# A change to a kernel

A Trainium2 kernel in raw Bass. Each change is traced through the code before it is run; then its result is given, and at the end why.

## The inputs

From the reference program:

~~~python
kernel_name = 'mk_pixart_seq_d4_seqx_r8_1f26ae'
~~~

The reference program's inputs, by name, type and shape:

~~~text
x: float32 [4, 256, 128]
cond_1024: float32 [4, 128]
ctx_1024: float32 [4, 1601, 128]
L0_xcond_ln_gamma: float32 [128]
L0_xcond_ln_beta: float32 [128]
L0_xcond_Wq: float32 [128, 128]
L0_xcond_Wk: float32 [128, 128]
L0_xcond_Wv: float32 [128, 128]
L0_xcond_router_W: float32 [384, 3]
L0_xcond_router_b: float32 [3]
L0_xcond_e_w1: float32 [3, 384, 256]
L0_xcond_e_b1: float32 [3, 256]
L0_xcond_e_w2: float32 [3, 256, 128]
L0_xcond_e_b2: float32 [3, 128]
L0_xcond_gate_w1: float32 [384, 128]
L0_xcond_gate_b1: float32 [128]
L0_xcond_gate_w2: float32 [128, 128]
L0_xcond_gate_b2: float32 [128]
L0_xcond_out_w: float32 [128, 128]
L0_xcond_out_b: float32 [128]
L1_xcond_ln1_g: float32 [128]
L1_xcond_ln1_b: float32 [128]
L1_xcond_aff1_w: float32 [128, 256]
L1_xcond_aff1_b: float32 [256]
L1_xcond_ln2_g: float32 [128]
L1_xcond_ln2_b: float32 [128]
L1_xcond_aff2_w: float32 [128, 256]
L1_xcond_aff2_b: float32 [256]
L1_xcond_sa_qw: float32 [128, 128]
L1_xcond_sa_qb: float32 [128]
L1_xcond_sa_kw: float32 [128, 128]
L1_xcond_sa_kb: float32 [128]
L1_xcond_sa_vw: float32 [128, 128]
L1_xcond_sa_vb: float32 [128]
L1_xcond_sa_ow: float32 [128, 128]
L1_xcond_sa_ob: float32 [128]
L1_xcond_ca_qw: float32 [128, 128]
L1_xcond_ca_qb: float32 [128]
L1_xcond_ca_kw: float32 [128, 128]
L1_xcond_ca_kb: float32 [128]
L1_xcond_ca_vw: float32 [128, 128]
L1_xcond_ca_vb: float32 [128]
L1_xcond_ca_ow: float32 [128, 128]
L1_xcond_ca_ob: float32 [128]
L1_xcond_ffn_w1: float32 [128, 512]
L1_xcond_ffn_b1: float32 [512]
L1_xcond_ffn_w2: float32 [512, 128]
L1_xcond_ffn_b2: float32 [128]
L2_xcond_ln1_w: float32 [256, 128]
L2_xcond_ln1_b: float32 [256]
L2_xcond_ln2_w: float32 [256, 128]
L2_xcond_ln2_b: float32 [256]
L2_xcond_ln3_w: float32 [256, 128]
L2_xcond_ln3_b: float32 [256]
L2_xcond_qkv_w: float32 [384, 128]
L2_xcond_sa_out_w: float32 [128, 128]
L2_xcond_q_w: float32 [128, 128]
L2_xcond_k_w: float32 [128, 128]
L2_xcond_v_w: float32 [128, 128]
L2_xcond_ca_out_w: float32 [128, 128]
L2_xcond_ffn_w1: float32 [512, 128]
L2_xcond_ffn_b1: float32 [512]
L2_xcond_ffn_w2: float32 [128, 512]
L2_xcond_ffn_b2: float32 [128]
L3_xcond_w_ada: float32 [128, 1152]
L3_xcond_b_ada: float32 [1152]
L3_xcond_w_qkv: float32 [128, 384]
L3_xcond_b_qkv: float32 [384]
L3_xcond_w_so: float32 [128, 128]
L3_xcond_b_so: float32 [128]
L3_xcond_w_q: float32 [128, 128]
L3_xcond_b_q: float32 [128]
L3_xcond_w_kv: float32 [128, 256]
L3_xcond_b_kv: float32 [256]
L3_xcond_w_co: float32 [128, 128]
L3_xcond_b_co: float32 [128]
L3_xcond_w_m1: float32 [128, 1024]
L3_xcond_b_m1: float32 [1024]
L3_xcond_w_m2: float32 [512, 128]
L3_xcond_b_m2: float32 [128]
~~~

## The kernel

This version passes the check below. Parts that the changes do not touch are left out, as marked.

~~~python
import numpy as np
import concourse.bass as bass
from concourse import mybir
F32 = mybir.dt.float32
BF16 = mybir.dt.bfloat16
ALU = mybir.AluOpType
ACT = mybir.ActivationFunctionType
AX = mybir.AxisListType
P = 128
D = 128
HEADS, HD = 16, 8
GROUP = 4
GROUPS = HEADS // GROUP
BATCHES, TOK, CTX = 4, 256, 1601
PAIR = 2
N = PAIR * TOK
CTX_TILES = -(-CTX // P)
SHIFT, WIN = 32, 64
TOPK = 16
# ... lines 20 to 24 left out
SCALE = float(np.float32(1.0) / np.sqrt(np.float32(HD)))
LOW = -3.0e38
BY_DIM = np.array([(h, d) for d in range(HD) for h in range(HEADS)])
BY_GROUP = np.array([(GROUP * g + j, d) for g in range(GROUPS) for d in range(HD) for j in range(GROUP)])
# ... lines 29 to 65 left out
class SemaphoreSet:
    def __init__(self, nc, name, n):
        self.sems = [nc.alloc_semaphore(f"{name}{i}") for i in range(n)]
        self.range = range(self.sems[0].num, self.sems[0].num + n)
        self.used = 0
    def take(self, n=1):
        got = self.sems[self.used:self.used + n]
        self.used += n
        return got[0] if n == 1 else got
def build_program(nc, x_in, ctx_in, cond_in, weights_in, modw_in, bias_in, const_in, rope_in, out, last_stage=99):
# ... lines 76 to 80 left out
    ident = sb("ident", [P, P])
# ... lines 82 to 88 left out
    tmp_a = sb("tmp_a", [P, N])
# ... lines 90 to 96 left out
    k_room = sb("k_room", [P, 3 * GROUP * CTX], BF16)
    values = sb("values", [P, PAIR * CTX_TILES, VROW])
    attn_tok = sb("attn_tok", [P, PAIR, 2, D])
    attn = sb("attn", [P, N])
    heads_out = sb("heads_out", [P, TOK])
# ... lines 102 to 104 left out
    neg_parts = sb("neg_parts", [P, 2, 2, 3, GROUP], BF16)
    neg_rows = [sb(f"neg_rows{i}", [24, P], BF16) for i in range(2)]
    sums_inv = sb("sums_inv", [P, 2, GROUP])
    shared = sb("shared", [P, 9920])
    slots = [k_room[:, i * GROUP * CTX:(i + 1) * GROUP * CTX] for i in range(3)]
    slots.append(shared[:, 9920 - GROUP * CTX // 2:9920].bitcast(BF16))
    k_stack = [v.rearrange("p (j n) -> p j n", j=GROUP) for v in slots]
    k_tokens = k_room[:, 0:HEADS * N].rearrange("p (h n) -> p h n", h=HEADS)
    def part(first, shape):
        size = int(np.prod(shape))
        v = shared[:, first:first + size]
# ... lines 116 to 127 left out
    probs = [part(1024 * i, [GROUP, TOK]) for i in range(4)]
# ... lines 129 to 131 left out
    v0 = part(PAIR * CTX, [PAIR * CTX_TILES, D])
    probs0 = [part(PAIR * CTX + PAIR * CTX_TILES * D + TOK * i, [TOK]) for i in range(3)]
    neg_row0 = shared[0:1, 7424:7424 + N]
    untaken = [part(CTX * i, [CTX]) for i in range(2)]
    weight_e = [part(CTX * (2 + i), [CTX]) for i in range(2)]
    probs_t = [part(4 * CTX + CTX_TILES * P * i, [CTX_TILES, P]) for i in range(2)]
    best = sb("best", [P, 2, TOPK + 1])
    ps = nc.alloc_psum_tensor("ps", [P, 8, 512], F32)
# ... lines 140 to 142 left out
    def bias(name, i=0):
# ... lines 144 to 155 left out
    def tile_rows(t):
        return min(P, CTX - t * P)
    def load_constants():
        s, other = semaphores()
        loaded, cond_loaded, filled, silu_done, mod_ready, biased, step = [s.take() for _ in range(7)]
        with nc.Block() as block:
            @block.sync
            def _(sp):
# ... lines 164 to 167 left out
                sp.dma_start(ident[:, :], const_in[:, 0:P]).then_inc(loaded, 16)
# ... lines 169 to 182 left out
            def _(dve):
# ... lines 184 to 186 left out
                dve.tensor_copy(ident16[:, :], ident[:, :])
# ... lines 188 to 211 left out
    def load_pair(pair):
        s, other = semaphores()
        loaded, copied, made = s.take(), s.take(), s.take()
        with nc.Block() as block:
# ... lines 216 to 223 left out
            def _(dve):
# ... lines 225 to 228 left out
                for i, name in enumerate(("1aff1", "1aff2")):
                    for b in range(PAIR):
                        dve.tensor_scalar(lnw[:, i, b, 0:1], modc(name, b, 0), bias(f"1g{i + 1}"), None, ALU.mult)
                        dve.scalar_tensor_tensor(lnw[:, i, b, 1:2], modc(name, b, 0), bias(f"1b{i + 1}"),
# ... lines 233 to 255 left out
    def layer_norm(eps, affine):
# ... lines 257 to 259 left out
        with nc.Block() as block:
# ... lines 261 to 269 left out
            def _(act):
                act.wait_ge(centred, 1)
                act.activation(tmp_b[:, :], tmp_a[:, :], ACT.Square).then_inc(squared, 1)
                act.wait_ge(var_ready, 1)
                act.wait_ge(mean_ready, 1)
                act.activation(tmp_b[:, :], var, ACT.Sqrt, bias=eps_col[eps]).then_inc(root_done, 1)
            @block.vector
            def _(dve):
                dve.wait_ge(mean_ready, 1)
                dve.tensor_tensor(tmp_a[:, :], x[:, :], mean, ALU.subtract).then_inc(centred, 1)
# ... lines 280 to 283 left out
                dve.tensor_tensor(tmp_a[:, :], tmp_a[:, :], tmp_b[:, :], ALU.mult).then_inc(scaled, 1)
                dve.wait_ge(scaled, 1)
                for b in range(PAIR):
                    scale, shift = affine(b)
                    dve.tensor_scalar(normed[:, b * TOK:(b + 1) * TOK], tmp_a[:, b * TOK:(b + 1) * TOK],
                                      scale, shift, ALU.mult, ALU.add).then_inc(done, 1)
    def dense(jobs):
        s, other = semaphores()
        product_ready, emptied = s.take(), s.take()
        with nc.Block() as block:
# ... lines 294 to 297 left out
            def _(pe):
                for i, (terms, dst, func, b) in enumerate(jobs):
                    if i >= 4:
                        pe.wait_ge(emptied, i - 3)
                    for k, (lhs, rhs) in enumerate(terms):
# ... lines 303 to 305 left out
            def _(act):
                for i, (terms, dst, func, b) in enumerate(jobs):
                    act.wait_ge(product_ready, i + 1)
                    act.activation(dst, ps[:, i % 4, 0:dst.shape[1]], func, bias=b).then_inc(emptied, 1)
    def add_to_x(terms, b_col, gate=None):
        s, other = semaphores()
        product_ready, gated, added = s.take(), s.take(), s.take()
        with nc.Block() as block:
# ... lines 314 to 317 left out
            def _(pe):
                for k, (lhs, rhs) in enumerate(terms):
# ... lines 320 to 322 left out
            def _(dve):
# ... lines 324 to 331 left out
                for b in range(PAIR):
                    cols = slice(b * TOK, (b + 1) * TOK)
                    dve.tensor_scalar(tmp_a[:, cols], ps[:, 0, cols], b_col, gate(b), ALU.add, ALU.mult) \
                        .then_inc(gated, 1)
                dve.wait_ge(gated, PAIR)
                dve.tensor_tensor(x[:, :], tmp_a[:, :], x[:, :], ALU.add).then_inc(added, 1)
    def project_heads(split_jobs, value_jobs, w_v, rope=False, load_rope=False, fourth_slot=False):
        s, other = semaphores()
        (proj_ready, exact_done, hi_done, rest_done, mid_done, lo_done, turned, rotated, v_ready, v_done,
         rope_loaded, filled) = [s.take() for _ in range(12)]
        with nc.Block() as block:
# ... lines 343 to 354 left out
            def _(pe):
                v_next = 0
                def value_group(i):
                    if i >= 2:
                        pe.wait_ge(v_done, i - 1)
                    for k, (src, tile) in enumerate(value_jobs[i]):
                        mm = pe.matmul(ps[0:src.shape[1], 4 + i % 2, k * D:(k + 1) * D], src, w_v, start=True, stop=True)
                    mm.then_inc(v_ready, 1)
                for c, (src, wk, wr, b, cos, sin, dst) in enumerate(split_jobs):
# ... lines 364 to 380 left out
            def _(act):
                v_next = 0
                def value_group(i):
                    act.wait_ge(v_ready, i + 1)
                    jobs = value_jobs[i]
                    rows, tile = jobs[0][0].shape[1], jobs[0][1]
                    dst = values[0:rows, tile:tile + len(jobs), 0:HEADS * VH] \
                        .rearrange("p t (h c) -> p t h c", c=VH)[:, :, :, 0:HD]
                    src = ps[0:rows, 4 + i % 2, 0:len(jobs) * D].rearrange("p (t h d) -> p t h d", t=len(jobs), d=HD)
                    for k in range(len(jobs)):
                        mm = act.copy(dst[:, k], src[:, k])
                    mm.then_inc(v_done, 1)
                for c, (src, wk, wr, b, cos, sin, dst) in enumerate(split_jobs):
                    n = src.shape[1]
                    if rope:
                        act.wait_ge(rotated, c + 1)
                        act.copy(dst[:, 0, :], split_f[:, c % 2, 0:n]).then_inc(hi_done, 1)
                    else:
                        act.wait_ge(proj_ready, c + 1)
                        if c >= 2:
                            act.wait_ge(rest_done, c - 1)
                        act.activation(split_f[:, c % 2, 0:n], ps[:, c % 2, 0:n], ACT.Identity, bias=b) \
                            .then_inc(exact_done, 1)
                        act.activation(dst[:, 0, :], ps[:, c % 2, 0:n], ACT.Identity, bias=b).then_inc(exact_done, 1)
# ... lines 405 to 411 left out
            def _(dve):
                if load_rope:
                    dve.wait_ge(rope_loaded, 16)
                for c, (src, wk, wr, b, cos, sin, dst) in enumerate(split_jobs):
# ... lines 416 to 426 left out
                    dve.tensor_tensor(rest, exact, dst[:, 0, :], ALU.subtract).then_inc(rest_done, 1)
                    dve.wait_ge(rest_done, c + 1)
# ... lines 429 to 442 left out
    def load_keys(sp, u, ring, terms, copies):
        b, g, slot = u // GROUPS, u % GROUPS, u % ring
        for i in range(3):
            sp.dma_start(k_stack[slot][8 * i:8 * i + 8, :, :],
                         k_parts[32 * g:32 * g + 32, i, b * CTX:(b + 1) * CTX]).then_inc(terms[slot], 16)
        sp.wait_ge(terms[slot], 48 * (u // ring + 1))
        for j in (1, 2):
            sp.dma_start(k_stack[slot][24 * j:24 * j + 24, :, :], k_stack[slot][0:24, :, :]) \
                .then_inc(copies[slot], 16)
    HALF = (CTX + 1) // 2
    def attention(kind, v_bias):
        s, other = semaphores()
        cross = kind == "cross"
        tiles = CTX_TILES if cross else 2
        units = PAIR * GROUPS
        steps = units * tiles
# ... lines 459 to 461 left out
        (st_ready, exp_done, pv_done, a_ready, max_done, small, neg_ready, neg_turned, rows_ready,
         o_copied, o_turned, normalised, all_turned, inverted, cleared) = [s.take() for _ in range(15)]
        chunks = {"cross": 16, "self": 2, "window": 1}[kind]
        smalls = 4 if cross else 3
        keys_of = tile_rows if cross else (lambda t: P)
        a_at = [round(chunks * t / tiles) for t in range(tiles + 1)]
        def key(rows, u, j, at, n):
            b, g = u // GROUPS, u % GROUPS
            if cross:
                return k_stack[u % 4][0:rows, j, at:at + n]
            return k_tokens[0:rows, 4 * g + j, b * TOK + at:b * TOK + at + n]
        def query(rows, u, j, at, n):
            b, g = u // GROUPS, u % GROUPS
            return q_stack[0:rows, 4 * g + j, b * TOK + at:b * TOK + at + n]
        with nc.Block() as block:
            @block.sync
            def _(sp):
                sp.sem_clear(other)
                def rows_out(u):
                    b, g = u // GROUPS, u % GROUPS
                    sp.wait_ge(rows_ready, u + 1)
                    for qt in range(2):
                        sp.dma_start(q_stack[96:99, 4 * g:4 * g + 4, b * TOK + qt * P:b * TOK + (qt + 1) * P],
                                     neg_rows[u % 2][12 * qt:12 * qt + 12, :]).then_inc(neg_loaded[u % 2], 16)
                if cross:
# ... lines 487 to 491 left out
                    for u in range(1, units):
                        rows_out(u)
                        if u + 3 < units:
                            sp.wait_ge(st_ready, 2 * tiles * u)
                            load_keys(sp, u + 3, 4, k_terms, k_copies)
                else:
                    load_token_keys(sp, k_terms[0], q_loaded)
                    for u in range(units):
                        rows_out(u)
            @block.tensor
            def _(pe):
                def phase_a(u, c):
# ... lines 504 to 509 left out
                    if cross:
                        r, half = c // 2, c % 2
                        j, qt = r // 2, r % 2
                        for col in range(0, HALF - half, 512):
                            width = min(512, HALF - half - col)
                            mm = pe.matmul(ps[:, bank + col // 512, 0:width], query(SCORE_ROWS, u, j, qt * P, P),
                                           key(SCORE_ROWS, u, j, half * HALF + col, width), start=True, stop=True)
                    elif kind == "self":
                        for i in range(4):
                            j, qt = (4 * c + i) // 2, i % 2
                            mm = pe.matmul(ps[:, bank + i // 2, (i % 2) * TOK:(i % 2 + 1) * TOK],
                                           query(SCORE_ROWS, u, j, qt * P, P), key(SCORE_ROWS, u, j, 0, TOK),
                                           start=True, stop=True)
                    else:
                        for r in range(8):
                            j, qt = r // 2, r % 2
                            for h in range(2):
                                at = qt * P + h * WIN
# ... lines 528 to 538 left out
                def scores_t(n):
# ... lines 540 to 542 left out
                    rows = keys_of(t)
                    for hp in range(2):
                        if n >= 1:
                            pe.wait_ge(exp_done, 2 * n - 1 + hp)
                        for i in range(2):
# ... lines 548 to 554 left out
                            else:
                                mm = pe.matmul(ps[0:rows, 4 + hp, i * TOK:(i + 1) * TOK],
                                               key(MAX_ROWS, u, j, t * P, rows), query(MAX_ROWS, u, j, 0, TOK),
                                               start=True, stop=True)
                        mm.then_inc(st_ready, 1)
                def weighted(n):
                    u, t = n // tiles, n % tiles
                    b, g = u // GROUPS, u % GROUPS
                    rows = keys_of(t)
                    pe.wait_ge(exp_done, 2 * (n + 1))
                    if t == 0 and u >= 1:
                        pe.wait_ge(normalised, u)
                    for j in range(4):
                        lhs = values[0:rows, b * tiles + t, (4 * g + j) * VH:(4 * g + j) * VH + 32]
                        if kind == "window":
                            mm = pe.matmul(ps[32 * j:32 * j + 32, 6, t * P:(t + 1) * P], lhs,
                                           probs[n % 4][:, j, 0:P], start=True, stop=True)
                        else:
                            mm = pe.matmul(ps[32 * j:32 * j + 32, 6, 0:TOK], lhs, probs[n % 4][0:rows, j, :],
                                           start=(t == 0), stop=(t == tiles - 1))
                    mm.then_inc(pv_done, 1)
                def turn_heads(u):
                    pe.wait_ge(o_copied, u + 1)
                    for qt in range(2):
                        mm = pe.transpose(ps[:, 6, TOK + qt * P:TOK + (qt + 1) * P], heads_out[:, qt * P:(qt + 1) * P],
                                          ident[:, :])
                    mm.then_inc(o_turned, 1)
# ... lines 582 to 584 left out
                for u in range(2 if cross else units):
# ... lines 586 to 589 left out
                if not cross:
                    turn_maxima(units - 1)
                for n in range(steps + 2):
# ... lines 593 to 595 left out
                    if n > tiles and n % tiles == 2 % tiles:
                        turn_heads((n - 2) // tiles - 1)
                    if cross and n < steps:
                        if u + 2 < units:
                            for c in range(a_at[t], a_at[t + 1]):
                                phase_a(u + 2, c)
                        if t == 1 and u + 1 < units:
                            turn_maxima(u + 1)
                    if n >= 2:
                        weighted(n - 2)
                turn_heads(units - 1)
                pe.wait_ge(normalised, units)
                for i in range(2 * PAIR):
                    mm = pe.transpose(ps[:, 0, i * P:(i + 1) * P], attn_tok[:, i // 2, i % 2, :], ident[:, :])
                mm.then_inc(all_turned, 1)
            @block.vector
            def _(dve):
# ... lines 613 to 642 left out
                    dve.wait_ge(small, k + 1)
                    dve.scalar_tensor_tensor(rest, m, -1.0, parts[:, :, 0, :], ALU.mult, ALU.subtract) \
                        .then_inc(small, 1)
                    dve.wait_ge(small, k + 2)
                    dve.tensor_copy(parts[:, :, 1, :], rest).then_inc(small, 1)
                    dve.wait_ge(small, k + 3)
                    dve.tensor_tensor(parts[:, :, 2, :], rest, parts[:, :, 1, :], ALU.subtract).then_inc(neg_ready, 1)
                def heads_to_tokens(u):
                    b, g = u // GROUPS, u % GROUPS
                    dve.wait_ge(o_turned, u + 1)
                    got = ps[:, 6, TOK:2 * TOK].rearrange("p (t j c) -> p t j c", t=2, j=GROUP)
                    dve.reciprocal(sums_inv[:, :, :], got[:, :, :, HD]).then_inc(inverted, 1)
                    dve.wait_ge(inverted, u + 1)
                    dst = attn_tok[:, b, :, 32 * g:32 * g + 32].rearrange("p t (j d) -> p t j d", j=GROUP)
                    inv = sums_inv[:, :, :].unsqueeze(3).to_broadcast([P, 2, GROUP, HD])
                    dve.tensor_tensor(dst, got[:, :, :, 0:HD], inv, ALU.mult).then_inc(normalised, 1)
                if kind == "window":
                    for i in range(4):
                        dve.memset(probs[i][:, :, 0:P], 0.0).then_inc(cleared, 1)
                if cross:
                    maxima_of(0)
                    maxima_of(1)
                    for u in range(units):
                        if u + 2 < units:
                            maxima_of(u + 2, u - 1 if u >= 1 else None)
                        elif u >= 1:
                            heads_to_tokens(u - 1)
                    heads_to_tokens(units - 1)
                else:
                    for u in range(units):
                        maxima_of(u)
                    for u in range(units):
                        heads_to_tokens(u)
            @block.scalar
            def _(act):
                def rows_of_maxima(u):
                    act.wait_ge(neg_turned, u + 1)
                    if u >= 2:
                        act.wait_ge(neg_loaded[u % 2], 32 * (u // 2))
                    act.copy(neg_rows[u % 2][:, :], ps[0:24, 7, 0:P // 2].bitcast(BF16)).then_inc(rows_ready, 1)
                def copy_heads(u):
                    act.wait_ge(pv_done, (u + 1) * tiles)
                    if u >= 1:
                        act.wait_ge(o_turned, u)
                    act.copy(heads_out[:, :], ps[:, 6, 0:TOK]).then_inc(o_copied, 1)
                if kind == "window":
                    act.wait_ge(cleared, 4)
                for u in range(1 if cross else units):
                    rows_of_maxima(u)
                for n in range(steps):
                    u, t = n // tiles, n % tiles
                    rows = keys_of(t)
                    if n >= 4:
                        act.wait_ge(pv_done, n - 3)
                    for hp in range(2):
                        act.wait_ge(st_ready, 2 * n + hp + 1)
                        if kind == "window":
                            for h in range(2):
                                half = slice(h * WIN, (h + 1) * WIN)
                                src = ps[half, 4 + hp, 0:2 * WIN].rearrange("p (j q) -> p j q", j=2)
                                e = act.activation(probs[n % 4][half, 2 * hp:2 * hp + 2, half], src,
                                                   ACT.Exp, scale=SCALE)
                        else:
                            src = ps[0:rows, 4 + hp, :].rearrange("p (j q) -> p j q", j=2)
                            e = act.activation(probs[n % 4][0:rows, 2 * hp:2 * hp + 2, :], src,
                                               ACT.Exp, scale=SCALE)
                        e.then_inc(exp_done, 1)
                    if t == 1 and u >= 1:
                        copy_heads(u - 1)
                    if cross and t == 1 and u + 1 < units:
                        rows_of_maxima(u + 1)
                copy_heads(units - 1)
                act.wait_ge(all_turned, 1)
                b_ap = 0.0 if v_bias is None else v_bias
                act.activation(attn[:, :], ps[:, 0, :], ACT.Identity, bias=b_ap).then_inc(o_copied, 1)
    def top_attention(v_bias):
        s, other = semaphores()
        q_loaded = s.take()
        k_terms, k_copies = s.take(3), s.take(3)
        (s_ready, top8, taken8, top16, taken16, e_done, rest_done, weight_done, t_ready, t_copied,
# ... lines 723 to 730 stand in the diff
            def _(sp):
                sp.sem_clear(other)
                load_keys(sp, 0, 3, k_terms, k_copies)
                load_queries(sp, q_loaded)
                for u in range(1, units):
                    if u >= 3:
                        sp.wait_ge(s_ready, 8 * (u - 2))
                    load_keys(sp, u, 3, k_terms, k_copies)
            @block.tensor
            def _(pe):
                def score_tile(i):
                    u, r = i // 8, i % 8
                    b, g, slot, j, qt = u // GROUPS, u % GROUPS, u % 3, r // 2, r % 2
                    if r == 0:
                        pe.wait_ge(k_copies[slot], 32 * (u // 3 + 1))
                    if i >= 1:
                        pe.wait_ge(e_done, i)
                    for col in range(0, CTX, 512):
                        width = min(512, CTX - col)
                        mm = pe.matmul(ps[:, col // 512, 0:width],
                                       q_stack[0:SCORE_ROWS, 4 * g + j, b * TOK + qt * P:b * TOK + (qt + 1) * P],
                                       k_stack[slot][0:SCORE_ROWS, j, col:col + width], start=True, stop=True)
# ... lines 753 to 774 stand in the diff
                        mm = pe.matmul(ps[32 * j:32 * j + 32, 6, qt * P:(qt + 1) * P],
                                       values[0:rows, b * CTX_TILES + t, h * VH:h * VH + 32],
                                       probs_t[i % 2][0:rows, t, :], start=(t == 0), stop=(t == CTX_TILES - 1))
                    mm.then_inc(pv_done, 1)
# ... lines 779 to 797 stand in the diff
                mm.then_inc(all_turned, 1)
            @block.vector
            def _(dve):
# ... lines 801 to 807 stand in the diff
                    inv = sums_inv[:, :, :].unsqueeze(3).to_broadcast([P, 2, GROUP, HD])
                    dve.tensor_tensor(dst, got[:, :, :, 0:HD], inv, ALU.mult).then_inc(normalised, 1)
                for i in range(total):
                    top, left = best[:, i % 2, :], untaken[i % 2]
                    dve.wait_ge(s_ready, i + 1)
                    if i >= 2:
                        dve.wait_ge(e_done, i - 1)
                        dve.wait_ge(rest_done, i - 1)
                    dve.max(top[:, 0:8], scores).then_inc(top8, 1)
                    if i >= 2:
                        dve.wait_ge(weight_done, i - 1)
                    dve.wait_ge(top8, i + 1)
                    dve.tensor_scalar(top[:, TOPK:TOPK + 1], top[:, 0:1], -SCALE, None, ALU.mult)
                    dve.match_replace(left, top[:, 0:8], scores, LOW).then_inc(taken8, 1)
                    dve.wait_ge(taken8, i + 1)
# ... lines 823 to 843 stand in the diff
                        act.wait_ge(o_turned, u)
                    act.copy(heads_out[:, :], ps[:, 6, 0:TOK]).then_inc(o_copied, 1)
                for i in range(total + 1):
                    if i < total:
# ... lines 848 to 865 stand in the diff
            def _(pool):
                for i in range(total):
                    pool.wait_ge(rest_done, i + 1)
                    pool.wait_ge(e_done, i + 1)
                    pool.tensor_tensor(weight_e[i % 2], weight_e[i % 2], untaken[i % 2], ALU.subtract) \
                        .then_inc(weight_done, 1)
    def project_prototypes():
        jobs = [([(w("0q"), normed[:, :])], tmp_a[:, :])]
        flat = ctx[:, :, :].rearrange("p b n -> p (b n)")
        k_flat = k0.rearrange("p b n -> p (b n)")
        for c in range(0, PAIR * CTX, 512):
            n = min(512, PAIR * CTX - c)
            jobs.append(([(w("0k"), flat[:, c:c + n])], k_flat[:, c:c + n]))
        for b in range(PAIR):
            for t in range(CTX_TILES):
                rows = tile_rows(t)
                jobs.append(([(ctx[:, b, t * P:t * P + rows], w("0v"))], v0[0:rows, b * CTX_TILES + t, :]))
        s, other = semaphores()
        product_ready, act_emptied, dve_emptied = s.take(), s.take(), s.take()
        with nc.Block() as block:
            @block.sync
            def _(sp):
                sp.sem_clear(other)
            @block.tensor
            def _(pe):
                for i, (terms, dst) in enumerate(jobs):
                    if i >= 4:
                        pe.wait_ge(act_emptied if i % 2 == 0 else dve_emptied, (i - 4) // 2 + 1)
                    lhs, rhs = terms[0]
                    pe.matmul(ps[0:dst.shape[0], i % 4, 0:dst.shape[1]], lhs, rhs, start=True, stop=True) \
                        .then_inc(product_ready, 1)
            @block.scalar
            def _(act):
                for i, (terms, dst) in enumerate(jobs):
                    if i % 2 == 0:
                        act.wait_ge(product_ready, i + 1)
                        act.copy(dst, ps[0:dst.shape[0], i % 4, 0:dst.shape[1]]).then_inc(act_emptied, 1)
            @block.vector
            def _(dve):
                for i, (terms, dst) in enumerate(jobs):
                    if i % 2 == 1:
                        dve.wait_ge(product_ready, i + 1)
                        dve.tensor_copy(dst, ps[0:dst.shape[0], i % 4, 0:dst.shape[1]]).then_inc(dve_emptied, 1)
    def prototype_attention():
        s, other = semaphores()
        (a_ready, max_done, neg_ready, neg_turned, row_ready, st_ready, exp_done, pv_done, batch_done, inverted,
         scaled) = [s.take() for _ in range(11)]
        scale0 = float(D) ** -0.5
        tiles = CTX_TILES
        with nc.Block() as block:
            @block.sync
            def _(sp):
                sp.sem_clear(other)
            @block.tensor
            def _(pe):
                for b in range(PAIR):
                    for r in range(4):
                        n = b * 4 + r
                        qt, half = r // 2, r % 2
                        bank = 2 * (n % 2)
                        if n >= 2:
                            pe.wait_ge(max_done, n - 1)
                        for col in range(0, HALF - half, 512):
                            width = min(512, HALF - half - col)
                            mm = pe.matmul(ps[:, bank + col // 512, 0:width],
                                           tmp_a[:, b * TOK + qt * P:b * TOK + (qt + 1) * P],
                                           k0[:, b, half * HALF + col:half * HALF + col + width], start=True, stop=True)
                        mm.then_inc(a_ready, 1)
                pe.wait_ge(neg_ready, 1)
                for i in range(4):
                    mm = pe.transpose(ps[0:1, 4, i * P:(i + 1) * P], max8[:, i:i + 1], ident[:, :])
                mm.then_inc(neg_turned, 1)
                pe.wait_ge(row_ready, 1)
                for n in range(PAIR * tiles + 1):
                    if n < PAIR * tiles:
                        b, t = n // tiles, n % tiles
                        rows = tile_rows(t)
                        if n >= 2:
                            pe.wait_ge(exp_done, n - 1)
                        st = ps[0:rows, n % 2, 0:TOK]
                        pe.matmul(st, k0[:, b, t * P:t * P + rows], tmp_a[:, b * TOK:(b + 1) * TOK],
                                  start=True, stop=False)
                        pe.matmul(st, ones[0:1, 0:rows], neg_row0[:, b * TOK:(b + 1) * TOK],
                                  start=False, stop=True).then_inc(st_ready, 1)
                    if n >= 1:
                        m = n - 1
                        b, t = m // tiles, m % tiles
                        rows = tile_rows(t)
                        pe.wait_ge(exp_done, n)
                        pe.matmul(ps[:, 4 + 2 * b, 0:TOK], v0[0:rows, m, :], probs0[m % 3][0:rows, :],
                                  start=(t == 0), stop=(t == tiles - 1))
                        pe.matmul(ps[:, 5 + 2 * b, 0:TOK], ones[0:rows, :], probs0[m % 3][0:rows, :],
                                  start=(t == 0), stop=(t == tiles - 1)).then_inc(pv_done, 1)
            @block.vector
            def _(dve):
# ... lines 961 to 972 left out
                for b in range(PAIR):
                    cols = slice(b * TOK, (b + 1) * TOK)
                    dve.wait_ge(pv_done, (b + 1) * tiles)
# ... lines 976 to 980 left out
            def _(act):
                for n in range(PAIR * tiles):
                    rows = tile_rows(n % tiles)
                    act.wait_ge(st_ready, n + 1)
                    if n >= 3:
                        act.wait_ge(pv_done, n - 2)
                    act.activation(probs0[n % 3][0:rows, :], ps[0:rows, n % 2, 0:TOK], ACT.Exp, scale=scale0) \
                        .then_inc(exp_done, 1)
    def route():
# ... lines 990 to 992 left out
        with nc.Block() as block:
# ... lines 994 to 1004 left out
            def _(dve):
# ... lines 1006 to 1012 left out
                dve.tensor_tensor(tmp_a[:, :], router_p[:, 0, :], router_p[:, 1, :], ALU.max).then_inc(step, 1)
                dve.wait_ge(step, 1)
                dve.tensor_tensor(tmp_a[:, :], tmp_a[:, :], router_p[:, 2, :], ALU.max).then_inc(step, 1)
                dve.wait_ge(step, 2)
                for e in range(3):
                    dve.tensor_tensor(router_p[:, e, :], router_p[:, e, :], tmp_a[:, :], ALU.subtract).then_inc(step, 1)
# ... lines 1019 to 1023 left out
                dve.reciprocal(tmp_a[:, :], tmp_b[:, :]).then_inc(step, 1)
                dve.wait_ge(step, 8)
                for e in range(3):
                    dve.tensor_tensor(router_p[:, e, :], router_p[:, e, :], tmp_a[:, :], ALU.mult).then_inc(step, 1)
            @block.scalar
            def _(act):
                for e in range(3):
                    act.wait_ge(step, 3 + e)
                    act.activation(router_p[:, e, :], router_p[:, e, :], ACT.Exp).then_inc(exp_done, 1)
    def hidden_of_experts():
        s, other = semaphores()
        product_ready, emptied = s.take(), s.take()
        with nc.Block() as block:
# ... lines 1037 to 1040 left out
            def _(pe):
                for i in range(7):
                    if i >= 4:
                        pe.wait_ge(emptied, 2 * (i - 3))
                    for k, rhs in enumerate((normed[:, :], attn[:, :])):
# ... lines 1046 to 1049 left out
            def _(act):
                for i in range(7):
                    act.wait_ge(product_ready, i + 1)
                    for b in range(PAIR):
                        cols = slice(b * TOK, (b + 1) * TOK)
                        col = modc("0gate1", b) if i == 6 else modc("0e1", b, i)
                        act.activation(hidden[:, i, cols], ps[:, i % 4, cols], ACT.Silu, bias=col).then_inc(emptied, 1)
    def mix_experts():
        s, other = semaphores()
        product_ready, gate_done, weighed, mixed, out_ready, gated, added = [s.take() for _ in range(7)]
        with nc.Block() as block:
# ... lines 1061 to 1064 left out
            def _(pe):
# ... lines 1066 to 1071 left out
                pe.matmul(ps[:, 4, :], w("0out"), tmp_a[:, :], start=True, stop=True).then_inc(out_ready, 1)
            @block.scalar
            def _(act):
                act.wait_ge(product_ready, 4)
                act.activation(tmp_b[:, :], ps[:, 3, :], ACT.Sigmoid, bias=bias("0gate2")).then_inc(gate_done, 1)
            @block.vector
            def _(dve):
                for e in range(3):
                    dve.wait_ge(product_ready, e + 1)
                    dst = tmp_a[:, :] if e == 0 else router_p[:, e, :]
                    dve.scalar_tensor_tensor(dst, ps[:, e, :], bias("0e2", e), router_p[:, e, :], ALU.add, ALU.mult) \
                        .then_inc(weighed, 1)
                for e in (1, 2):
# ... lines 1085 to 1087 left out
                    dve.tensor_tensor(tmp_a[:, :], tmp_a[:, :], router_p[:, e, :], ALU.add).then_inc(mixed, 1)
                dve.wait_ge(out_ready, 1)
                dve.wait_ge(gate_done, 1)
                dve.scalar_tensor_tensor(tmp_b[:, :], ps[:, 4, :], bias("0out"), tmp_b[:, :], ALU.add, ALU.mult) \
# ... lines 1092 to 1094 left out
    def swiglu():
        s, other = semaphores()
        product_ready, silu_done, multiplied = s.take(), s.take(), s.take()
        with nc.Block() as block:
# ... lines 1099 to 1113 left out
            def _(act):
                for c in range(4):
                    act.wait_ge(product_ready, 2 * c + 1)
                    act.activation(hidden[:, c, :], ps[:, (2 * c) % 4, :], ACT.Silu, bias=bias("3f1", c)) \
                        .then_inc(silu_done, 1)
            @block.vector
            def _(dve):
                for c in range(4):
                    dve.wait_ge(product_ready, 2 * c + 2)
                    dve.wait_ge(silu_done, c + 1)
                    dve.scalar_tensor_tensor(hidden[:, c, :], ps[:, (2 * c + 1) % 4, :], bias("3f1", 4 + c),
                                             hidden[:, c, :], ALU.add, ALU.mult).then_inc(multiplied, 1)
    ctx_flat = ctx[:, :, :].rearrange("p b n -> p (b n)")
    def self_jobs(src, layer, rope=False):
        jobs = []
        for n, dst in (("sq", q_parts[:, :, :]), ("sk", k_parts[:, :, 0:N])):
# ... lines 1130 to 1134 left out
            else:
                jobs.append((src, w(f"{layer}{n}"), None, bias(f"{layer}{n}"), None, None, dst))
        values_ = [[(src[:, i * P:(i + 1) * P], i) for i in range(4)]]
        return jobs, values_
    def cross_jobs(src, layer, rope=False):
# ... lines 1140 to 1142 left out
        else:
            jobs = [(src, w(f"{layer}cq"), None, bias(f"{layer}cq"), None, None, q_parts[:, :, :])]
        for b in range(PAIR):
            for c in range(0, CTX, 512):
# ... lines 1147 to 1151 left out
                else:
                    jobs.append((ctx[:, b, c:c + n], w(f"{layer}ck"), None, bias(f"{layer}ck"), None, None, dst))
        groups = []
        for b in range(PAIR):
            for first in range(0, CTX_TILES, 4):
                groups.append([(ctx[:, b, t * P:t * P + tile_rows(t)], b * CTX_TILES + t)
                               for t in range(first, min(first + 4, CTX_TILES))])
# ... lines 1159 to 1164 left out
    with nc.Fori(0, BATCHES // PAIR) as pair:
        first_turn = turn[0]
        load_pair(pair)
        layer_norm(1e-5, lambda b: (bias("0g"), bias("0b")))
# ... lines 1169 to 1173 left out
        if last_stage >= 1:
            layer_norm(1e-5, lambda b: (lnw[:, 0, b, 0:1], lnw[:, 0, b, 1:2]))
            project_heads(*self_jobs(normed[:, :], 1), w("1sv"))
            attention("self", bias("1sv"))
            add_to_x([(w("1so"), attn[:, :])], bias("1so"))
        if last_stage >= 2:
            project_heads(*cross_jobs(x[:, :], 1), w("1cv"), fourth_slot=True)
            attention("cross", bias("1cv"))
            add_to_x([(w("1co"), attn[:, :])], bias("1co"))
        if last_stage >= 3:
            layer_norm(1e-5, lambda b: (lnw[:, 1, b, 0:1], lnw[:, 1, b, 1:2]))
            dense([([(w("1f1", i), normed[:, :])], hidden[:, i, :], ACT.Gelu, bias("1f1", i)) for i in range(4)])
            add_to_x([(w("1f2", i), hidden[:, i, :]) for i in range(4)], bias("1f2"))
# ... lines 1187 to 1191 left out
        if last_stage >= 5:
# ... lines 1193 to 1197 left out
            dense([([(w("2f1", i), normed[:, :])], hidden[:, i, :], ACT.Gelu, bias("2f1", i)) for i in range(4)])
            add_to_x([(w("2f2", i), hidden[:, i, :]) for i in range(4)], bias("2f2"))
        if last_stage >= 6:
            layer_norm(1e-6, lambda b: (modc("3ada", b, 1), modc("3ada", b, 0)))
            project_heads(*self_jobs(normed[:, :], 3), w("3sv"))
            attention("window", bias("3sv"))
            add_to_x([(w("3so"), attn[:, :])], bias("3so"), lambda b: modc("3ada", b, 2))
        if last_stage >= 7:
            layer_norm(1e-6, lambda b: (modc("3ada", b, 4), modc("3ada", b, 3)))
            project_heads(*cross_jobs(normed[:, :], 3), w("3cv"))
            top_attention(bias("3cv"))
            add_to_x([(w("3co"), attn[:, :])], bias("3co"), lambda b: modc("3ada", b, 5))
        if last_stage >= 8:
            layer_norm(1e-6, lambda b: (modc("3ada", b, 7), modc("3ada", b, 6)))
            swiglu()
            add_to_x([(w("3f2", i), hidden[:, i, :]) for i in range(4)], bias("3f2"), lambda b: modc("3ada", b, 8))
# ... lines 1214 to 1288 left out
def kernel(**inputs):
# ... lines 1290 to 1297 left out
    got = np.asarray(r.results[0]["out_0"])
    return np.roll(got.transpose(0, 2, 1).reshape(BATCHES, TOK, D), SHIFT, axis=1)
~~~

## The check

Each version is built for the chip and then run in the instruction-level simulator with its race detector on. The run must end, and the outputs must be finite and agree with the reference within bounds. A version can fail by a data race, a semaphore race, a deadlock, NaN or inf, wrong values, a read of memory that it has not written, or a refusal by the build. The simulator fills memory that was never written with NaN and refuses most reads of bytes that still belong to an earlier tile.

## Change 1, to the kernel above

~~~diff
--- before.py
+++ after.py
@@ -723,8 +723,10 @@
          pv_done, o_copied, o_turned, inv_done, normalised, all_turned) = [s.take() for _ in range(16)]
         units = PAIR * GROUPS
         total = units * 8
-        quads = [(q, min(4, CTX_TILES - q)) for q in range(0, CTX_TILES, 4)]
-        nq = len(quads)
+        def turned_at(t):
+            return ps[:, (4, 5, 7, 4)[t // 4], (t % 4) * P:(t % 4 + 1) * P]
+        turned_heads = ps[:, 4, TOK:2 * TOK]
+        heads_tok = tmp_a[:, 0:TOK]
         scores = ps[:, 0:4, :].rearrange("p a b -> p (a b)")[:, 0:CTX]
         with nc.Block() as block:
             @block.sync
@@ -753,22 +755,25 @@
                     mm.then_inc(s_ready, 1)
                 def turn_weights(i):
                     pe.wait_ge(weight_done, i + 1)
-                    for q, (first, count) in enumerate(quads):
-                        n = i * nq + q
-                        if n >= 2:
-                            pe.wait_ge(t_copied, n - 1)
-                        for k in range(count):
-                            t = first + k
-                            rows = tile_rows(t)
-                            mm = pe.transpose(ps[0:rows, 4 + n % 2, k * P:(k + 1) * P],
-                                              weight_e[i % 2][:, t * P:t * P + rows], ident[:, :])
-                        mm.then_inc(t_ready, 1)
+                    if i >= 1:
+                        pe.wait_ge(t_copied, 3 * i)
+                    for t in range(12):
+                        mm = pe.transpose(turned_at(t), weight_e[i % 2][:, t * P:(t + 1) * P], ident[:, :])
+                        if t in (7, 11):
+                            mm.then_inc(t_ready, 1)
+                def turn_last(i):
+                    pe.wait_ge(t_copied, 3 * i + 1)
+                    rows = tile_rows(12)
+                    mm = pe.transpose(turned_at(12)[0:rows, :], weight_e[i % 2][:, 12 * P:12 * P + rows], ident[:, :])
+                    if i % 8 == 2 and i > 8:
+                        mm = turn_heads(i // 8 - 1)
+                    mm.then_inc(t_ready, 1)
                 def weighted(i):
                     u, r = i // 8, i % 8
                     b, g, j, qt = u // GROUPS, u % GROUPS, r // 2, r % 2
-                    pe.wait_ge(t_copied, (i + 1) * nq)
+                    pe.wait_ge(t_copied, 3 * (i + 1))
                     if r == 0 and u >= 1:
-                        pe.wait_ge(normalised, u)
+                        pe.wait_ge(o_copied, u)
                     for t in range(CTX_TILES):
                         rows = tile_rows(t)
                         h = 4 * g + j
@@ -779,19 +784,20 @@
                 def turn_heads(u):
                     pe.wait_ge(o_copied, u + 1)
                     for qt in range(2):
-                        mm = pe.transpose(ps[:, 6, TOK + qt * P:TOK + (qt + 1) * P], heads_out[:, qt * P:(qt + 1) * P],
+                        mm = pe.transpose(turned_heads[:, qt * P:(qt + 1) * P], heads_out[:, qt * P:(qt + 1) * P],
                                           ident[:, :])
-                    mm.then_inc(o_turned, 1)
+                    return mm
                 pe.wait_ge(q_loaded, 16 * 9)
-                for i in range(total + 2):
+                for i in range(total + 3):
                     if i < total:
                         score_tile(i)
-                    if i > 2 and (i - 2) % 8 == 0:
-                        turn_heads((i - 2) // 8 - 1)
-                    if i >= 2:
+                    if 2 <= i < total + 2:
                         turn_weights(i - 2)
-                        weighted(i - 2)
-                turn_heads(units - 1)
+                    if i >= 3:
+                        weighted(i - 3)
+                    if 2 <= i < total + 2:
+                        turn_last(i - 2)
+                turn_heads(units - 1).then_inc(t_ready, 1)
                 pe.wait_ge(normalised, units)
                 for i in range(2 * PAIR):
                     mm = pe.transpose(ps[:, 7, i * P:(i + 1) * P], attn_tok[:, i // 2, i % 2, :], ident[:, :])
@@ -801,7 +807,7 @@
                 def heads_to_tokens(u):
                     b, g = u // GROUPS, u % GROUPS
                     dve.wait_ge(o_turned, u + 1)
-                    got = ps[:, 6, TOK:2 * TOK].rearrange("p (t j c) -> p t j c", t=2, j=GROUP)
+                    got = heads_tok.rearrange("p (t j c) -> p t j c", t=2, j=GROUP)
                     dve.reciprocal(sums_inv[:, :, :], got[:, :, :, HD]).then_inc(inv_done, 1)
                     dve.wait_ge(inv_done, u + 1)
                     dst = attn_tok[:, b, :, 32 * g:32 * g + 32].rearrange("p t (j d) -> p t j d", j=GROUP)
@@ -823,21 +829,28 @@
                     dve.max(top[:, 8:16], left).then_inc(top16, 1)
                     dve.wait_ge(top16, i + 1)
                     dve.match_replace(left, top[:, 8:16], left, LOW).then_inc(taken16, 1)
-                    if i % 8 == 1 and i > 8:
+                    if i % 8 == 5 and i > 12:
                         heads_to_tokens(i // 8 - 1)
                 heads_to_tokens(units - 1)
             @block.scalar
             def _(act):
                 def copy_turned(i):
-                    for q, (first, count) in enumerate(quads):
-                        n = i * nq + q
-                        rows = tile_rows(first)
-                        act.wait_ge(t_ready, n + 1)
-                        if q == 0 and i >= 2:
-                            act.wait_ge(pv_done, i - 1)
-                        act.copy(probs_t[i % 2][0:rows, first:first + count, :],
-                                 ps[0:rows, 4 + n % 2, 0:count * P].rearrange("p (t q) -> p t q", t=count)) \
-                            .then_inc(t_copied, 1)
+                    rows, slot = tile_rows(12), probs_t[i % 2]
+                    act.wait_ge(t_ready, 3 * i + 1)
+                    if i >= 2:
+                        act.wait_ge(pv_done, i - 1)
+                    act.copy(slot[:, 0:8, :], ps[:, 4:6, :].rearrange("p a (t q) -> p (a t) q", t=4)) \
+                        .then_inc(t_copied, 1)
+                    act.wait_ge(t_ready, 3 * i + 2)
+                    act.copy(slot[:, 8:12, :], ps[:, 7, :].rearrange("p (t q) -> p t q", t=4)).then_inc(t_copied, 1)
+                    act.wait_ge(t_ready, 3 * i + 3)
+                    if i % 8 == 2 and i > 8:
+                        copy_turned_heads(i // 8 - 1)
+                    act.copy(slot[0:rows, 12, :], turned_at(12)[0:rows, :]).then_inc(t_copied, 1)
+                def copy_turned_heads(u):
+                    if u >= 1:
+                        act.wait_ge(normalised, u)
+                    act.copy(heads_tok, turned_heads).then_inc(o_turned, 1)
                 def copy_heads(u):
                     act.wait_ge(pv_done, 8 * (u + 1))
                     if u >= 1:
@@ -848,18 +861,19 @@
                         top, left = best[:, i % 2, :], untaken[i % 2]
                         act.wait_ge(taken8, i + 1)
                         if i >= 2:
-                            act.wait_ge(t_ready, (i - 1) * nq)
+                            act.wait_ge(t_ready, 3 * (i - 1))
                         act.activation(weight_e[i % 2], scores, ACT.Exp, bias=top[:, TOPK:TOPK + 1], scale=SCALE) \
                             .then_inc(e_done, 1)
-                    if i >= 9 and i % 8 == 1 and i < total:
-                        copy_heads(i // 8 - 1)
-                    if i >= 1:
-                        copy_turned(i - 1)
-                    if i < total:
                         act.wait_ge(taken16, i + 1)
                         act.activation(left, left, ACT.Exp, bias=top[:, TOPK:TOPK + 1], scale=SCALE) \
                             .then_inc(rest_done, 1)
+                    if i >= 1:
+                        copy_turned(i - 1)
+                    if i >= 10 and i % 8 == 2 and i < total:
+                        copy_heads(i // 8 - 1)
                 copy_heads(units - 1)
+                act.wait_ge(t_ready, 3 * total + 1)
+                copy_turned_heads(units - 1)
                 act.wait_ge(all_turned, 1)
                 act.activation(attn[:, :], ps[:, 7, :], ACT.Identity, bias=v_bias).then_inc(o_copied, 1)
             @block.gpsimd
~~~

### Trace

1. The hunks in order.
   - Setup: `quads` and `nq` go. `turned_at(t)` maps weight tiles 0-3 to PSUM bank 4, 4-7 to bank 5, 8-11 to bank 7, and 12 to bank 4 columns 0-127. `turned_heads` is bank 4 columns 256-511. `heads_tok` is `tmp_a[:, 0:TOK]`.
   - Tensor queue: `turn_weights` is split into twelve tiles (two `t_ready` increments) and `turn_last` (a third). `weighted` waits `3 * (i + 1)` on `t_copied`, and on `o_copied` where it waited on `normalised`.
   - Tensor loop: `turn_heads` returns `mm`. The order becomes score, `turn_weights(i-2)`, `weighted(i-3)`, `turn_last(i-2)`.
   - Vector: `heads_to_tokens` reads `heads_tok`, and is called at `i % 8 == 5`.
   - Scalar: `copy_turned` makes three copies, and `copy_turned_heads` is new and increments `o_turned`.
   - Scalar loop: the second Exp moves ahead of `copy_turned`, and `copy_heads` moves behind it, to `i % 8 == 2`.

2. Sizes. `units = 2 * 4 = 8`, `total = 64`, `CTX_TILES = 13`, and the last tile has 1601 - 1536 = 65 rows. `turned_at` indexes `t // 4` over 0 to 3, which the four-entry tuple covers. Banks 4, 5 and 7 each hold 4 * 128 = 512 fp32 values, exactly one bank. Bank 6 stays with `weighted`, and banks 0-3 with the scores.

3. Operands. The copy `ps[:, 4:6, :].rearrange("p a (t q) -> p (a t) q", t=4)` has bank step 512 = 4 * 128, so the eight tiles merge into one regular step, matching `slot[:, 0:8, :]`. ScalarE may read PSUM and write SBUF. The transposes write PSUM in fp32 with 128 rows, or 65 for tile 12. `heads_tok` is SBUF written by ScalarE and read by VectorE. No illegal operand shows.

4. Can PE write bank 4 again while ScalarE still reads it? The Trainium skill's PSUM page says that two engines on one bank and quadrant collide even at disjoint columns. `turn_last(i)` waits `t_copied >= 3 * i + 1`, which is the copy of banks 4 and 5 of the same `i`. The next `turn_weights(i + 1)` waits `3 * (i + 1)`, all three copies. ScalarE may be reading bank 7 during `turn_last`, but that is another bank. The two waits close the suspicion.

5. Can `weight_e` or `probs_t` be overwritten early? The Exp at `i` waits `t_ready >= 3 * (i - 1)`, the increment of `turn_last(i - 2)`, the last reader of that slot. The first copy at `i` waits `pv_done >= i - 1`, the increment of `weighted(i - 2)`. Both slots alternate by two, so each wait covers the right reader.

6. The start of the pipeline. PE trip 2 runs `score_tile(2)` (needs `e_done >= 2`), then `turn_weights(0)` and `turn_last(0)`. ScalarE trip 1 runs Exp 1, the remaining Exp 1, then `copy_turned(0)`, which waits `t_ready` at 1, 2, 3. `turn_last(0)` needs `t_copied >= 1`, supplied by the first copy. PE trip 3 does `score_tile(3)`, which needs Exp 2, and that needs `t_ready >= 3`, now met. Then come `turn_weights(1)` (`t_copied >= 3`), `weighted(0)` (`t_copied >= 3`) and `turn_last(1)`. ScalarE trip 2 is in `copy_turned(1)` and meets these. No block so far.

7. In general, ScalarE trip `i` ends with `copy_turned(i - 1)`, whose third wait is `t_ready >= 3 * (i - 1) + 3`. That value arrives from `turn_last(i - 1)`, in PE trip `i + 1`. Before it in that PE trip stands `weighted(i - 2)`. So ScalarE cannot leave trip `i` until PE has passed `weighted(i - 2)`. Does any `weighted` wait on something ScalarE issues later than that?

8. The first unit change. `weighted(8)` has `u = 1`, `r = 0`, so it runs `pe.wait_ge(o_copied, u)` with value 1. It is called in PE trip 11, after `turn_weights(9)` and before `turn_last(9)`. The producer is `copy_heads(0)`, whose line ends `.then_inc(o_copied, 1)`. Its call is `if i >= 10 and i % 8 == 2 and i < total: copy_heads(i // 8 - 1)`, first true at `i = 10`, and it stands after `if i >= 1: copy_turned(i - 1)`, which in this trip is `copy_turned(9)`.

9. The counts. `copy_turned(9)` waits `t_ready` at 28, 29 and 30. Each of `i = 0..8` gives three increments, 27 in all by the end of PE trip 10. PE trip 11 gives 28 and 29 in `turn_weights(9)`. The thirtieth comes only from `turn_last(9)`, since its `mm.then_inc(t_ready, 1)` is the one increment left in that trip. `turn_last(9)` follows `weighted(8)` in program order. PE is therefore held at `o_copied >= 1` with `t_ready = 29`, and ScalarE is held at `t_ready >= 30` with `o_copied = 0`.

10. Could another increment break the circle? `o_copied` is raised only in `copy_heads` and in the last activation after the loop, both later on ScalarE. `t_ready` is raised only on PE, in `turn_weights`, `turn_last` and after the loop. The wait of `weighted(8)` stands before all the remaining ones. Reordering cannot help: the skill's TensorE page allows only a weight load to pass earlier matmuls, with matmuls in order, and gives ScalarE as strict FIFO. The semaphores are fresh ones from `s.take()`, and their clears are among left-out lines, so a count of 0 at entry is taken from the passing version's use.

11. Is PE certain to reach trip 11? `score_tile(11)` needs `e_done >= 11`, given by Exp 10 at the head of ScalarE trip 10. `turn_weights(9)` needs `weight_done >= 10` and `t_copied >= 27`, both reachable from trip 9. `weighted(8)` first needs `t_copied >= 27`, also met. VectorE calls `heads_to_tokens(0)` only at `i = 13`, so it blocks nothing earlier.

12. Remaining places. `turn_last(10)` appends `turn_heads(0)` and needs `o_copied >= 1`, which trip 10 of ScalarE would have supplied had it ended. `copy_turned_heads` puts bank 4 columns 256-511 into `tmp_a`, ordered by `t_ready >= 33` and, for `u >= 1`, `normalised`. These are consistent, but never reached.

13. Weighing: no collision, slot reuse or illegal operand was found before PE trip 11. The circle between `weighted(8)`, `turn_last(9)`, `copy_turned(9)` and `copy_heads(0)` depends on no timing and is met on every schedule. The forecast is that the version hangs in `top_attention` at the first change of unit.

Verdict before the run: it deadlocks (chance of passing: 3 in 100).

### Result

The version deadlocked.

~~~text
DeadlockException: Deadlock detected!
simulate(): machine quiescent with 42 timeline(s) still parked — deadlock:
  core 0 I-10069: parked on SemWait { wait: SyncWait { sync_type: semaphore, id: 146, ant_name: Some("odd18"), wait_mode: sem_ge_imm, wait_value: Some(1), wait_reg: None }, receive_overhead_ns: 29 }
  core 0 I-12161: parked on SemWait { wait: SyncWait { sync_type: semaphore, id: 135, ant_name: Some("odd7"), wait_mode: sem_ge_imm, wait_value: Some(13), wait_reg: None }, receive_overhead_ns: 11 }
  core 0 I-12937: parked on SemWait { wait: SyncWait { sync_type: semaphore, id: 143, ant_name: Some("odd15"), wait_mode: sem_ge_imm, wait_value: Some(30), wait_reg: None }, receive_overhead_ns: 8 }
[cut]
~~~

## Trying a fix

Steps 8 to 10 found this fault: the message's `odd15` at 30 is the `t_ready` wait in `copy_turned(9)`, and `odd18` at 1 is the `o_copied` wait in `weighted(8)`. `copy_heads(0)` must precede `copy_turned(9)` on ScalarE.

~~~diff
--- before.py
+++ after.py
@@ -868,8 +868,8 @@
                         act.activation(left, left, ACT.Exp, bias=top[:, TOPK:TOPK + 1], scale=SCALE) \
                             .then_inc(rest_done, 1)
+                    if i >= 10 and i % 8 == 2 and i < total:
+                        copy_heads(i // 8 - 1)
                     if i >= 1:
                         copy_turned(i - 1)
-                    if i >= 10 and i % 8 == 2 and i < total:
-                        copy_heads(i // 8 - 1)
                 copy_heads(units - 1)
                 act.wait_ge(t_ready, 3 * total + 1)
~~~

At ScalarE trip 10, `copy_turned(8)` has already seen `turn_last(8)`, which follows `weighted(7)`, so `pv_done` is 8 and `copy_heads(0)` can run. Its increment releases `weighted(8)`, then `turn_last(9)`. Later units repeat this; `o_turned` reaches 1 in trip 11, before trip 18 needs it. The tail, never reached before, counts 193 on `t_ready` and 8 on `o_copied` consistently. A hidden race there is the remaining risk. Chance of passing: 90 in 100.

The patched version passed the check.

The pass confirms that the count reaches its end in every unit, the tail included; the patched version was not run on a chip. The patch cures the cycle. It gives up only the place of `copy_heads` behind `copy_turned`: the turned-weight copies of that trip now queue behind the heads copy. Placing `turn_last(i - 2)` before `weighted(i - 3)` is another place to mend (not run), but it would take `weighted` out from between the two groups of transposes.

## Why change 1 failed

The rule, from the code and the message, is that a queue held at a wait cannot issue the increment behind it. Before the change, `copy_heads` stood ahead of `copy_turned`, and `turn_weights` gave all its increments before `weighted`. The Trainium skill's page on debugging hangs names unsatisfiable waits as a cause of hangs, so a chip would hang too (not run).

The trace in hindsight. Steps 8 and 9 decided it, and both hold. The message's wait on `odd7` for 13, which is `s_ready`, agrees with step 11: the tensor queue issues `score_tile(11)` in trip 11 and never reaches `score_tile(12)`.

Step 10 took zero counts at entry from the passing version's use, since the clears are among left-out lines. The parked waits settle that no stale count met them. The bank, slot and operand checks of steps 2 to 5, and the later use of `tmp_a` in step 12, fit the pass of the patched version, which keeps those lines; that pass settles nothing about the chip.

To carry over. When a change puts a wait ahead of an increment on one queue, or moves the producer of that wait on another queue, trace the first trip where that wait is live. Check that the producer does not stand, directly or through other queues, behind a wait for an increment that the held queue issues only later.
